# A change to a kernel

A Trainium2 kernel in Tile for eight cores. Each change is traced through the code before it is run; then its result is given, and at the end why.

## The reference

~~~python
import numpy as np
import jax
import jax.numpy as jnp
def _softmax(x, axis=-1):
    return jax.nn.softmax(x, axis=axis)
def _gelu(x):
    return jax.nn.gelu(x, approximate=True)
def _silu(x):
    return jax.nn.silu(x)
def _sigmoid(x):
    return jax.nn.sigmoid(x)
def _layernorm(x, axis=-1, eps=1e-5):
    m = jnp.mean(x, axis=axis, keepdims=True)
    v = jnp.var(x, axis=axis, keepdims=True)
    return (x - m) / jnp.sqrt(v + eps)
def _scatter_add(tgt, idx, src, axis=0):
    return tgt.at[idx].add(src)
def _segment_sum(src, seg, n):
    return jax.ops.segment_sum(src, seg, n)
kernel_name = 'mk_conv_preact_d1_conv_nhwc768_8fdda3'
def setup_float32(seed: int = 0):
    np.random.seed(seed)
    _w = jnp.asarray
    def _rec_inputs():
        import jax
        import jax.numpy as jnp
        _gk = jax.random.key(0)
        x = 7.572e-06 + 1 * jax.random.normal(jax.random.fold_in(_gk, 1), (64, 14, 14, 768), jnp.float32)
        return x
    x = _rec_inputs()
    def _L0_conv_setup():
        import jax, jax.numpy as jnp
        import numpy as np
        B, H, W = (64, 14, 14)
        DIM, NH, LORA = (768, 12, 4)
        HD = DIM // NH
        key = jax.random.key(0)
        ks = jax.random.split(key, 12)
        s = 0.02
        return {'x': jax.random.normal(ks[0], (B, H, W, DIM), dtype=jnp.float32), 'qkv_w': jax.random.normal(ks[1], (3 * DIM, DIM), dtype=jnp.float32) * s, 'qkv_b': jax.random.normal(ks[2], (3 * DIM,), dtype=jnp.float32) * s, 'proj_w': jax.random.normal(ks[3], (DIM, DIM), dtype=jnp.float32) * s, 'proj_b': jax.random.normal(ks[4], (DIM,), dtype=jnp.float32) * s, 'la_q': jax.random.normal(ks[5], (LORA, DIM), dtype=jnp.float32) * s, 'lb_q': jax.random.normal(ks[6], (DIM, LORA), dtype=jnp.float32) * s, 'la_v': jax.random.normal(ks[7], (LORA, DIM), dtype=jnp.float32) * s, 'lb_v': jax.random.normal(ks[8], (DIM, LORA), dtype=jnp.float32) * s, 'rel_pos_h': jax.random.normal(ks[9], (2 * H - 1, HD), dtype=jnp.float32) * s, 'rel_pos_w': jax.random.normal(ks[10], (2 * W - 1, HD), dtype=jnp.float32) * s}
    _L0_conv_all = _L0_conv_setup()
    _L0_conv_in = {k: v for k, v in _L0_conv_all.items() if k in ('qkv_w', 'qkv_b', 'proj_w', 'proj_b', 'la_q', 'lb_q', 'la_v', 'lb_v', 'rel_pos_h', 'rel_pos_w', )}
    del _L0_conv_all
    return {
        "x": x,
        "L0_conv_qkv_w": _L0_conv_in["qkv_w"],
        "L0_conv_qkv_b": _L0_conv_in["qkv_b"],
        "L0_conv_proj_w": _L0_conv_in["proj_w"],
        "L0_conv_proj_b": _L0_conv_in["proj_b"],
        "L0_conv_la_q": _L0_conv_in["la_q"],
        "L0_conv_lb_q": _L0_conv_in["lb_q"],
        "L0_conv_la_v": _L0_conv_in["la_v"],
        "L0_conv_lb_v": _L0_conv_in["lb_v"],
        "L0_conv_rel_pos_h": _L0_conv_in["rel_pos_h"],
        "L0_conv_rel_pos_w": _L0_conv_in["rel_pos_w"],
    }
def reference_float32(x, L0_conv_qkv_w, L0_conv_qkv_b, L0_conv_proj_w, L0_conv_proj_b, L0_conv_la_q, L0_conv_lb_q, L0_conv_la_v, L0_conv_lb_v, L0_conv_rel_pos_h, L0_conv_rel_pos_w):
    import jax
    import jax.numpy as jnp
    def _L0_conv_ref(x, qkv_w, qkv_b, proj_w, proj_b, la_q, lb_q, la_v, lb_v, rel_pos_h, rel_pos_w):
        import jax, jax.numpy as jnp
        import numpy as np
        B, H, W = (64, 14, 14)
        DIM, NH, LORA = (768, 12, 4)
        HD = DIM // NH
        b, h, w, c = x.shape
        nh, hd = (NH, c // NH)
        scale = hd ** (-0.5)
        qkv = x @ qkv_w.T + qkv_b
        new_q = x @ la_q.T @ lb_q.T
        new_v = x @ la_v.T @ lb_v.T
        qkv = qkv.at[..., :c].add(new_q)
        qkv = qkv.at[..., 2 * c:].add(new_v)
        qkv = qkv.reshape(b, h * w, 3, nh, hd).transpose(2, 0, 3, 1, 4)
        qkv = qkv.reshape(3, b * nh, h * w, hd)
        q, k, v = (qkv[0], qkv[1], qkv[2])
        attn = jnp.einsum('bqd,bkd->bqk', q * scale, k)
        idx_h = jnp.arange(h)[:, None] - jnp.arange(h)[None, :] + (h - 1)
        idx_w = jnp.arange(w)[:, None] - jnp.arange(w)[None, :] + (w - 1)
        Rh = rel_pos_h[idx_h]
        Rw = rel_pos_w[idx_w]
        r_q = q.reshape(b * nh, h, w, hd)
        rel_h = jnp.einsum('bhwc,hkc->bhwk', r_q, Rh)
        rel_w = jnp.einsum('bhwc,wkc->bhwk', r_q, Rw)
        attn = (attn.reshape(b * nh, h, w, h, w) + rel_h[:, :, :, :, None] + rel_w[:, :, :, None, :]).reshape(b * nh, h * w, h * w)
        attn = jax.nn.softmax(attn, axis=-1)
        out = jnp.einsum('bqk,bkd->bqd', attn, v)
        out = out.reshape(b, nh, h, w, hd).transpose(0, 2, 3, 1, 4).reshape(b, h, w, c)
        return out @ proj_w.T + proj_b
    def _gn(v, G=32, eps=1e-5):
        B_, H_, W_, C_ = v.shape
        g = v.reshape(B_, H_, W_, G, C_ // G)
        m = jnp.mean(g, axis=(1, 2, 4), keepdims=True)
        s = jnp.var(g, axis=(1, 2, 4), keepdims=True)
        return ((g - m) / jnp.sqrt(s + eps)).reshape(v.shape)
    def _ln_c(v, eps=1e-6):
        m = jnp.mean(v, axis=-1, keepdims=True)
        s = jnp.var(v, axis=-1, keepdims=True)
        return (v - m) / jnp.sqrt(s + eps)
    def _ln_t(v, eps=1e-5):
        m = jnp.mean(v, axis=-1, keepdims=True)
        s = jnp.var(v, axis=-1, keepdims=True)
        return (v - m) / jnp.sqrt(s + eps)
    def _to_tokens(v):
        B_, H_, W_, C_ = v.shape
        return v.reshape(B_, H_ * W_, C_)
    def _from_tokens(t, like):
        return t.reshape(like.shape)
    x = x + _L0_conv_ref(_gn(x), L0_conv_qkv_w, L0_conv_qkv_b, L0_conv_proj_w, L0_conv_proj_b, L0_conv_la_q, L0_conv_lb_q, L0_conv_la_v, L0_conv_lb_v, L0_conv_rel_pos_h, L0_conv_rel_pos_w)
    return x
_drawn_inputs = setup_float32
def setup_float32(seed=0):
    import zlib
    import numpy as np
    out = dict(_drawn_inputs(seed))
    spreads = {}
    factors = {'L0_conv_qkv_b': 5.121,
     'L0_conv_proj_b': 2.778,
     'L0_conv_la_q': 8.0,
     'L0_conv_lb_q': 8.0,
     'L0_conv_la_v': 8.0,
     'L0_conv_lb_v': 8.0,
     'L0_conv_rel_pos_h': 8.0,
     'L0_conv_rel_pos_w': 8.0}
    for name, (base, spread) in spreads.items():
        noise = np.random.default_rng([zlib.crc32(name.encode()), seed]).standard_normal(out[name].shape)
        drawn = base * np.exp(spread * noise) if base else spread * noise
        out[name] = jnp.asarray(drawn.astype(out[name].dtype))
    for name, factor in factors.items():
        out[name] = (out[name] * factor).astype(out[name].dtype)
    return out
def setup_inputs():
    return {k: jnp.asarray(v).astype(jnp.bfloat16) for k, v in setup_float32(0).items()}
def reference(**inputs):
    out = reference_float32(**{k: v.astype(jnp.float32) for k, v in inputs.items()})
    return jax.tree.map(lambda v: v.astype(jnp.bfloat16), out)
~~~

## The kernel

This version passes the check below. Parts that the changes do not touch are left out, as marked.

~~~python
import ml_dtypes
import numpy as np
import concourse.bass as bass
import concourse.tile as tile
from concourse import mybir
from concourse.replica_groups import get_cc_xor_peer_info
BF = mybir.dt.bfloat16
F32 = mybir.dt.float32
ALU = mybir.AluOpType
ACTF = mybir.ActivationFunctionType
P = 128
D = 768
NC = 6
NH = 12
HD = 64
T = 196
NI = 8
NT = NI * T
NJ = 13
N_CORES = 8
EPS = 1e-5
RC_LO, RC_HI = 2.0 ** -64, 2.0 ** 100
def input_shard_spec():
    return {}
START = [j * P for j in range(11)] + [NT - T, NT - T + P, NT]
NLAND = 9
PIECES = [(j, 0, D) for j in range(9)] + [(j, h * D // 2, (h + 1) * D // 2) for j in range(9, 13) for h in range(2)]
V_START = list(range(T, NT, P)) + [NT]
V_UNITS = (4, 4, 4, 3, 3, 4, 0)
G = 96
NV = 3
def rows_of(j):
    return START[j + 1] - START[j]
def kernel(tc, ins, outs):
    nc = tc.nc
    x = ins["x"]
    out = outs[0]
    xf = x[:, :, :, :].rearrange("b h w c -> (b h w) c")
    of = out[:, :, :, :].rearrange("b h w c -> (b h w) c")
    ident_np = np.eye(P, dtype=np.float32)
# ... lines 41 to 59 left out
    land = nc.dram_tensor("land", [N_CORES - 1, START[NLAND], D], BF)
    with (
        tc.tile_pool(name="const", bufs=1) as const,
        tc.tile_pool(name="big", bufs=1) as big,
        tc.tile_pool(name="work", bufs=2) as work,
        tc.tile_pool(name="ps_mm", bufs=6, space=bass.MemoryType.PSUM) as ps_mm,
        tc.tile_pool(name="ps_po", bufs=2, space=bass.MemoryType.PSUM) as ps_po,
    ):
        def mm(name="mm"):
            return ps_mm.tile([P, 512], F32, tag="mm", name=name)
        xs = big.tile([P, NJ, D], BF, name="xs")
        wq = ins["L0_conv_qkv_w"]
        wp = ins["L0_conv_proj_w"]
        cst = const.tile([P, P + 27 + T], BF, name="cst")
        ident, rev_b, oh_f = cst[:, :P], cst[:, P : P + 27], cst[:, P + 27 :]
        def load_x(eng, j0, j1):
            if j1 - j0 == 1:
                n = rows_of(j0)
                eng.dma_start(out=xs[:n, j0, :], in_=xf[bass.ds(pid * NT + START[j0], n), :])
            else:
                eng.dma_start(out=xs[:, j0:j1, :],
                              in_=xf[bass.ds(pid * NT + START[j0], (j1 - j0) * P), :].rearrange("(j p) c -> p j c", p=P))
        aoT = big.tile([P, NC, NT], BF, name="aoT")
        spare = big.tile([P, 14 * D], BF, name="spare")
        land2 = big.tile([P, 2, N_CORES - 1, D], BF, name="land2")
        land3 = spare[:].rearrange("p (a r c) -> p a r c", a=2, r=7)
        wpT = big.tile([P, NC, D], BF, name="wpT")
        rhs_l = wpT[:].rearrange("p f c -> p (f c)")[:, : 2 * D].rearrange("p (a k j) -> p a k j", a=2, k=8)
        raw0 = aoT[:].rearrange("p c t -> p (c t)")[:, : 11 * D].rearrange("p (k c) -> p k c", k=11)
        raw1 = land2[:].rearrange("p a r c -> p (a r) c")
        q_raw, v_raw, k_raw = raw0[: G + 4, 0:8], raw1[: G + 4, 0:8], [raw0[:, 8:11], raw1[:, 8:11]]
        def load_rows(eng, src, o, t):
            eng.dma_start(out=t, in_=src[o : o + 384, :].rearrange("(k p) c -> p k c", p=P))
        def load_lora(eng, raw, o, h):
            eng.dma_start(out=raw[4:, 4 * h : 4 * h + 4], in_=wq[o + h * 384 : o + (h + 1) * 384, :].rearrange("(k p) c -> p k c", p=G))
        p_raw = [spare[:, 3 * h * D : 3 * (h + 1) * D].rearrange("p (k c) -> p k c", k=3) for h in range(2)]
        lb = const.tile([P, 2, NC, 4], BF, name="lb")
        relp = const.tile([P, 2, 2, HD], BF, name="relp")
        brow = const.tile([18, P], BF, name="brow")
        gm_s = const.tile([P, NC, 32], F32, name="gm_s")
        gt_s = const.tile([32, NC, P], BF, name="gt_s")
        pb_row = const.tile([P, D], BF, name="pb_row")
        vb_row = const.tile([P, D], BF, name="vb_row")
        rcs = const.tile([P, 2, NI, 2, 6], F32, name="rcs")
        good = const.tile([P, 2], F32, name="good")
        peer_good = const.tile([P, N_CORES - 1, 2], F32, name="peer_good")
        nc.gpsimd.memset(rcs[:, 1], 1.0)
        nc.gpsimd.memset(peer_good[:], 1.0)
        wT = big.tile([P, NC, 3 * D], BF, name="wT")
        zero = wT[:, NC - 1, 3 * D - 512 :]
        nc.vector.memset(zero, 0.0)
        nc.vector.memset(relp[:], 0.0)
        with tc.manual_schedule(engines={mybir.EngineType.SP, mybir.EngineType.Activation}):
            nc.sync.dma_start(out=cst[:], in_=d_cst[:, :])
            nc.scalar.dma_start(out=lb[:, 0], in_=ins["L0_conv_lb_q"][:, :].rearrange("(c p) r -> p c r", p=P))
            pid = nc.sync.partition_id()
            load_rows(nc.scalar, wq, D, k_raw[0])
            nc.scalar.dma_start(out=q_raw[0:4], in_=ins["L0_conv_la_q"][:, None, :].broadcast_to([4, 8, D]))
            load_x(nc.sync, 0, 2)
            load_lora(nc.sync, q_raw, 0, 0)
            nc.sync.dma_start(out=gm_s[:], in_=d_gm[:, :].rearrange("p (c g) -> p c g", c=NC))
            nc.sync.dma_start(out=gt_s[:], in_=d_gt[:, :].rearrange("g (c p) -> g c p", c=NC))
            load_lora(nc.sync, q_raw, 0, 1)
            nc.sync.dma_start(out=brow[:], in_=ins["L0_conv_qkv_b"][:].rearrange("(o p) -> o p", p=P))
            load_rows(nc.sync, wq, D + 384, k_raw[1])
            for a, nm in enumerate(("L0_conv_rel_pos_h", "L0_conv_rel_pos_w")):
                nc.sync.dma_start(out=relp[:27, a], in_=ins[nm][:, None, :].broadcast_to([27, 2, HD]))
            nc.sync.dma_start(out=lb[:, 1], in_=ins["L0_conv_lb_v"][:, :].rearrange("(c p) r -> p c r", p=P))
            nc.sync.dma_start(out=v_raw[0:4], in_=ins["L0_conv_la_v"][:, None, :].broadcast_to([4, 8, D]))
            load_lora(nc.sync, v_raw, 2 * D, 0)
            load_x(nc.sync, 2, 5)
            load_lora(nc.sync, v_raw, 2 * D, 1)
            nc.sync.dma_start(out=vb_row[:], in_=ins["L0_conv_qkv_b"][2 * D :].rearrange("(a c) -> a c", a=1).broadcast_to([P, D]))
            load_x(nc.sync, 5, 7)
            load_x(nc.sync, 7, 10)
            for j in range(10, NJ):
                load_x(nc.sync, j, j + 1)
            for h in range(2):
                load_rows(nc.sync, wp, h * 384, p_raw[h])
            nc.sync.dma_start(out=pb_row[:], in_=ins["L0_conv_proj_b"][:].rearrange("(a c) -> a c", a=1).broadcast_to([P, D]))
        bias_f = const.tile([P, 18], F32, name="bias_f")
        def bias_cols():
            ps = ps_mm.tile([P, 18], BF, tag="mm", name="bq_ps")
            nc.tensor.transpose(ps[:], brow[:], ident[:18, :18])
            nc.vector.tensor_copy(bias_f[:, 0:6], ps[:, 0:6])
            nc.vector.tensor_scalar(bias_f[:, 6:12], ps[:, 6:12], 0.125, None, ALU.mult)
        mhalf = const.tile([32, NI], F32, name="mhalf")
        nc.vector.memset(mhalf[:], -0.5)
        Ka = [big.tile([P, NC, 2, T], BF, name=f"Ka{b}") for b in range(2)]
        Va = [big.tile([98, 2, NH, 65], BF, name=f"Va{b}") for b in range(NV)]
        Vt = [big.tile([P, NH, 65], BF, name=f"Vt{b}") for b in range(3)]
        def one_hot(b):
            for lo, e in ((64, 0), (0, 1)):
                nc.gpsimd.tensor_copy(
                    Ka[b][lo : lo + 64, :, e, :],
                    oh_f[lo : lo + 64, None, :].broadcast_to([64, NC, T]),
                )
        xT = big.tile([P, NC, NT], BF, name="xT")
        def transpose_x(j):
            n = rows_of(j)
            ps = ps_mm.tile([P, NC, P], BF, tag="mm", name="xt_ps")
            for c in range(NC):
                nc.tensor.transpose(ps[:, c, :n], xs[:n, j, c * P : (c + 1) * P], ident[:n, :n])
            if j == 1:
                nc.vector.tensor_copy(xT[:, :, START[j] : START[j] + n], ps[:, :, :n])
            else:
                nc.scalar.copy(xT[:, :, START[j] : START[j] + n], ps[:, :, :n])
        def group_norm(i0, n, eng, tag=None):
            tag = i0 if tag is None else tag
            st = const.tile([P, NC, n, 6], F32, name=f"gn_st{tag}")
            for i in range(n):
                with tc.high_priority(offset=400):
                    for c in range(NC):
                        t0 = (i0 + i) * T
                        nc.vector.bn_stats(out=st[:, c, i, :], in_=xT[:, c, t0 : t0 + T])
                yield
            with tc.high_priority(offset=400):
                s6 = st[:].rearrange("p c i (h s) -> p (c i) h s", h=2)
                ex = const.tile([P, NC, n, 2, 2], F32, name=f"gn_ex{tag}")
                ef = ex[:].rearrange("p c i h s -> p (c i) h s")
                sq = const.tile([P, NC * n, 2], F32, name=f"gn_sq{tag}")
                nc.vector.tensor_tensor(sq[:], s6[:, :, :, 1], s6[:, :, :, 1], ALU.mult)
                nc.vector.tensor_copy(ef[:, :, :, 0], s6[:, :, :, 1])
                nc.vector.scalar_tensor_tensor(ef[:, :, :, 1], s6[:, :, :, 2], 1.0 / 98.0, sq[:], ALU.mult, ALU.add)
                gp = mm("gn_ps")
                for c in range(NC):
                    nc.tensor.matmul(gp[:32, : n * 4], gm_s[:, c, :], ex[:, c].rearrange("p i h s -> p (i h s)"),
                                     start=(c == 0), stop=(c == NC - 1))
                ms = const.tile([32, n, 2], F32, name=f"gn_ms{tag}")
                gv = gp[:32, : n * 4].rearrange("p (i h s) -> p i h s", h=2, s=2)
                m1 = const.tile([32, n, 2], F32, name=f"gn_m1{tag}")
                nc.vector.tensor_copy(m1[:], gv[:, :, 0])
                nc.vector.tensor_tensor(ms[:], gv[:, :, 1], m1[:], ALU.add)
                m2 = const.tile([32, n], F32, name=f"gn_m2{tag}")
                nc.vector.tensor_tensor(m2[:], ms[:, :, 0], ms[:, :, 0], ALU.mult)
                v = const.tile([32, n], F32, name=f"gn_v{tag}")
                nc.vector.scalar_tensor_tensor(v[:], ms[:, :, 1], EPS, m2[:], ALU.add, ALU.subtract)
                ab = const.tile([32, n, 2], F32, name=f"gn_ab{tag}")
                nc.gpsimd.tensor_tensor(ab[:, :, 0], v[:], mhalf[:, :n], ALU.pow)
                nc.vector.scalar_tensor_tensor(ab[:, :, 1], ms[:, :, 0], -1.0, ab[:, :, 0], ALU.mult, ALU.mult)
                ah = const.tile([32, 2, n, 2], BF, name=f"gn_ah{tag}")
                nc.vector.tensor_copy(ah[:, 0], ab[:])
                nc.vector.tensor_tensor(ah[:, 1], ab[:], ah[:, 0], ALU.subtract)
            yield
            with tc.high_priority(offset=400):
                bp = mm("gn_bp")
                for c in range(NC):
                    for m in range(2):
                        nc.tensor.matmul(bp[:, c * n * 2 : (c + 1) * n * 2], gt_s[:, c, :], ah[:, m].rearrange("p i s -> p (i s)"),
                                         start=(m == 0), stop=(m == 1))
                sb = const.tile([P, NC, n, 2], F32, name=f"gn_sb{tag}")
                nc.vector.tensor_copy(sb[:].rearrange("p c i s -> p (c i s)"), bp[:, : NC * n * 2])
            for i in range(n):
                for c in range(NC):
                    xc = xT[:, c, (i0 + i) * T : (i0 + i + 1) * T]
                    e = eng(i, c)
                    if e is nc.scalar:
                        nc.scalar.activation(xc, xc, ACTF.Identity, bias=sb[:, c, i, 1:2], scale=sb[:, c, i, 0:1])
                    else:
                        e.tensor_scalar(xc, xc, sb[:, c, i, 0:1], sb[:, c, i, 1:2], ALU.mult, ALU.add)
        def lora_rhs(a):
            ps = ps_mm.tile([P, NC, P], BF, tag="mm", name="lb_ps")
            for c in range(NC):
                nc.tensor.transpose(ps[:4, c, :], lb[:, a, c, :], ident)
            nc.vector.tensor_copy(rhs_l[:4, a].rearrange("p k j -> p (k j)"), ps[:4].rearrange("r c p -> r (c p)"))
        def evac_w(act, out_w, ps, scale):
            if act:
                nc.scalar.mul(out_w, ps, 1.0 if scale is None else scale)
            else:
                nc.vector.tensor_scalar(out_w, ps, 1.0 if scale is None else scale, None, ALU.mult)
        def prep_w(raw, dst, base, scale=None, cs=range(NC), act=lambda c: c % 2 == 0):
            for c in cs:
                ps = mm("w_ps")
                for k in range(3):
                    nc.tensor.matmul(ps[:, k * P : (k + 1) * P], raw[:, k, c * P : (c + 1) * P], ident, start=(k == 0), stop=(k == 2))
                evac_w(act(c), dst[:, c, base : base + 384], ps[:, :384], scale)
        def prep_lora(raw, a, base, h, cs=range(NC), act=lambda c: c % 2 == 0):
            for c in cs:
                ps = mm("w_ps")
                for k in range(4):
                    nc.tensor.matmul(ps[:, k * G : (k + 1) * G], raw[:, 4 * h + k, c * P : (c + 1) * P], rhs_l[: G + 4, a, 4 * h + k],
                                     start=(k == 0), stop=(k == 3))
                evac_w(act(c), wT[:, c, base + h * 384 : base + (h + 1) * 384], ps[:, :384], None)
        relT = const.tile([P, 2, 27], BF, name="relT")
        rst = const.tile([P, 2, 14, 32], BF, name="rst")
        def rel_setup():
            for a in range(2):
                ps = mm("rel_ps")
                nc.tensor.matmul(ps[:, :27], relp[:, a].rearrange("p d c -> p (d c)"), rev_b, start=True, stop=True)
                nc.vector.tensor_copy(relT[:, a, :], ps[:, :27])
            for a in range(2):
                for u in range(14):
                    s = 13 - u
                    nc.gpsimd.tensor_copy(rst[0:64, a, u, 0:14], relT[0:64, a, s : s + 14])
                    nc.gpsimd.tensor_copy(rst[64:128, a, u, 14:28], relT[64:128, a, s : s + 14])
        def qk_unit(i, o2):
            b, Qf = i % 2, Qf_of[i]
            ps = mm("qk_ps")
            pv = ps[:, : 2 * T].rearrange("p (o t) -> p o t", o=2)
            for d in range(2):
                oc = 2 * o2 + d
                for c in range(NC):
                    nc.tensor.matmul(pv[:, d], wT[:, c, oc * P : (oc + 1) * P], xT[:, c, i * T : (i + 1) * T], start=(c == 0), stop=(c == NC - 1))
            for d in range(2):
                oc = 2 * o2 + d
                if o2 < 3:
                    nc.scalar.activation(Qf[:, oc, :], pv[:, d], ACTF.Identity, bias=bias_f[:, oc : oc + 1])
                else:
                    nc.scalar.activation(Ka[b][0:64, oc - 6, 0, :], pv[0:64, d], ACTF.Identity, bias=bias_f[0:64, oc : oc + 1])
            if o2 < 3:
                cs = slice(2 * o2, 2 * o2 + 2)
                nc.vector.tensor_copy(Qa_of[i][0:64, 0, cs, :], Qf[0:64, cs, :])
                nc.vector.tensor_copy(Qa_of[i][64:128, 1, cs, :], Qf[64:128, cs, :])
            else:
                nc.vector.tensor_tensor(Ka[b][64:128, 2 * o2 - 6 : 2 * o2 - 4, 1, :], pv[64:128],
                                        bias_f[64:128, 2 * o2 : 2 * o2 + 2, None].broadcast_to([64, 2, T]), ALU.add)
        def v_chunk(j, n):
            t0, m = V_START[j], V_START[j + 1] - V_START[j]
            ps = mm("v_ps")
            for c in range(NC):
                nc.tensor.matmul(ps[:m, :384], xT[:, c, t0 : t0 + m], wT[:, c, 2 * D + n * 384 : 2 * D + (n + 1) * 384],
                                 start=(c == 0), stop=(c == NC - 1))
            nc.vector.tensor_tensor(Vt[j % 3][:m, n * 6 : (n + 1) * 6, 0:64], ps[:m, :384].rearrange("p (h d) -> p h d", h=6),
                                    vb_row[:m, n * 384 : (n + 1) * 384].rearrange("p (h d) -> p h d", h=6), ALU.add)
        def v_send(j):
            t0, t1 = V_START[j : j + 2]
            while t0 < t1:
                b, r = t0 // 98, t0 % 98
                n = min(t1 - t0, 98 - r)
                p0 = t0 - V_START[j]
                nc.sync.dma_start(out=Va[b // 2 % NV][r : r + n, b % 2], in_=Vt[j % 3][p0 : p0 + n])
                t0 += n
        def v_unit(i, k, n):
            t0 = i * T + k * 98
            ps = mm("v_ps")
            for c in range(NC):
                nc.tensor.matmul(ps[:98, :384], xT[:, c, t0 : t0 + 98], wT[:, c, 2 * D + n * 384 : 2 * D + (n + 1) * 384],
                                 start=(c == 0), stop=(c == NC - 1))
            nc.vector.tensor_tensor(Va[i % NV][:, k, n * 6 : (n + 1) * 6, 0:64], ps[:98, :384].rearrange("p (h d) -> p h d", h=6),
                                    vb_row[:98, n * 384 : (n + 1) * 384].rearrange("p (h d) -> p h d", h=6), ALU.add)
        def rel_unit(i, parts=(0, 1)):
            Qa = Qa_of[i]
            r4 = Qf_of[i][:].rearrange("p c (h w) -> p c h w", h=14)
            pss = {b: mm("rl_ps") for b in parts}
            for b in parts:
                gs = range(2 if b else 4)
                o4 = pss[b][:, : 2 * T].rearrange("p (c h w) -> p c h w", c=2, h=14)
                for u in range(14):
                    for g in gs:
                        c = 4 * b + g // 2 * 2
                        rows, cs, a = slice(32 * g, 32 * g + 32), slice(c, c + 2), g % 2
                        o, r = (o4[rows, :, :, u], r4[:, cs, :, u]) if a else (o4[rows, :, u, :], r4[:, cs, u, :])
                        nc.tensor.matmul(o, rst[:, a, u, :], r, start=(u == 0), stop=(u == 13), skip_group_check=True, tile_position=(0, 32 * g))
            for h in [h for h in range(3) if h // 2 in parts]:
                src = pss[h // 2][64 * (h % 2) : 64 * (h % 2) + 64, : 2 * T].rearrange("p (c t) -> p c t", c=2)
                nc.vector.tensor_copy(Qa[0:64, 1, 2 * h : 2 * h + 2, :], src)
                nc.scalar.copy(Qa[64:128, 0, 2 * h : 2 * h + 2, :], src)
        QC = ((0, 128), (128, 68))
        def s_unit(i, cc):
            b, Qa = i % 2, Qa_of[i]
            pts = []
            for e in range(2):
                st = mm("st")
                for k in range(2):
                    nc.tensor.matmul(st[:98, k * T : (k + 1) * T], Ka[b][:, cc, e, k * 98 : (k + 1) * 98], Qa[:, e, cc, :], start=True, stop=True)
                pt = work.tile([98, 2, T], BF, name="pt", bufs=6)
                nc.scalar.activation(pt[:].rearrange("p k t -> p (k t)"), st[:98, : 2 * T], ACTF.Exp)
                pts.append(pt)
            return pts
        def s_part(i, cc, qc):
            q0, qn = QC[qc]
            b, Qa = i % 2, Qa_of[i]
            st = mm("st")
            pv = work.tile([98, 2, 2, qn], BF, name=f"ptq{qc}", bufs=6 if qc else 3)[:]
            for e in range(2):
                for k in range(2):
                    m = (e * 2 + k) * qn
                    nc.tensor.matmul(st[:98, m : m + qn], Ka[b][:, cc, e, k * 98 : (k + 1) * 98], Qa[:, e, cc, q0 : q0 + qn], start=True, stop=True)
            nc.scalar.activation(pv.rearrange("p e k t -> p (e k t)"), st[:98, : 4 * qn], ACTF.Exp)
            return pv
        def pv_part(i, cc, pv, po, qc):
            qn = QC[qc][1]
            for e in range(2):
                hh = (cc % 3) * 2 + e
                for k in range(2):
                    nc.tensor.matmul(po[:qn, hh * 65 : (hh + 1) * 65], pv[:, e, k, :],
                                     Va[i % NV][:, k, cc * 2 + e, :], start=(k == 0), stop=(k == 1))
        def pv_unit(i, cc, pts, po):
            for e in range(2):
                hh = (cc % 3) * 2 + e
                for qc, (q0, qn) in enumerate(QC):
                    for k in range(2):
                        nc.tensor.matmul(po[qc][:qn, hh * 65 : (hh + 1) * 65], pts[e][:, k, q0 : q0 + qn],
                                         Va[i % NV][:, k, cc * 2 + e, :], start=(k == 0), stop=(k == 1))
        def norm_part(po, half, ao, qc, i):
            qn = QC[qc][1]
            pv = po[:qn, :390].rearrange("p (h d) -> p h d", h=6)
            if i is None:
                rc = work.tile([P, 6], F32, name="rc", bufs=2)[:qn, :, None]
            else:
                rc = rcs[:qn, qc, i, half, :, None]
            nc.vector.reciprocal(rc, pv[:, :, 64:65])
            nc.vector.tensor_tensor(ao[:qn, qc, half * 384 : (half + 1) * 384].rearrange("p (h d) -> p h d", h=6),
                                    pv[:, :, 0:64], rc.broadcast_to([qn, 6, 64]), ALU.mult)
        def norm_unit(po, half, ao, i):
            for qc in range(2):
                norm_part(po[qc], half, ao, qc, i)
        def guard_part(k):
            r = rcs[:].rearrange("p q i h s -> p (q i h s)")
            r = r[:, -12:] if k else r[:, :-12]
            w = r.shape[1]
            lo = work.tile([P, 2 * NI * 12], F32, name="g_lo", bufs=1)
            nc.vector.tensor_scalar(lo[:, :w], r, RC_LO, None, ALU.is_ge)
            nc.vector.scalar_tensor_tensor(lo[:, :w], r, RC_HI, lo[:, :w], ALU.is_le, ALU.mult)
            nc.vector.tensor_reduce(good[:, k : k + 1], lo[:, :w], mybir.AxisListType.X, ALU.min)
        def at_unit(i, half, ao, qcs=(0, 1)):
            ps = ps_mm.tile([P, 3, T], BF, tag="mm", name="at_ps")
            lo, hi = QC[qcs[0]][0], sum(QC[qcs[-1]])
            for f in range(3):
                for qc in qcs:
                    q0, qn = QC[qc]
                    nc.tensor.transpose(ps[:, f, q0 : q0 + qn], ao[:qn, qc, half * 384 + f * P : half * 384 + (f + 1) * P], ident[:qn, :qn])
            nc.vector.tensor_copy(aoT[:, half * 3 : (half + 1) * 3, i * T + lo : i * T + hi], ps[:, :, lo:hi])
        def proj_unit(j, h):
            n = rows_of(j)
            ps = mm("pr_ps")
            for f in range(NC):
                nc.tensor.matmul(ps[:n, :384], aoT[:, f, START[j] : START[j] + n], wpT[:, f, h * 384 : (h + 1) * 384],
                                 start=(f == 0), stop=(f == NC - 1))
            nc.vector.tensor_tensor(xs[:n, j, h * 384 : (h + 1) * 384], ps[:n, :384], xs[:n, j, h * 384 : (h + 1) * 384], ALU.add)
        def add_bias(j):
            n = rows_of(j)
            nc.gpsimd.tensor_tensor(xs[:n, j, :], xs[:n, j, :], pb_row[:n, :], ALU.add)
        Qa_of, Qf_of = {}, {}
        def new_q(i):
            Qa_of[i] = big.tile([P, 2, NC, T], BF, name="Qa", tag="Qa", bufs=2)
            Qf_of[i] = big.tile([P, NC, T], BF, name="Qf", tag="Qf", bufs=1)
        def qk_units(i, lo, hi):
            return [lambda o=o: qk_unit(i, o) for o in range(lo, hi)]
        def rel_units(i):
            return [lambda: rel_unit(i)]
        def v_units(i, n):
            return [lambda k=k: v_unit(i, k, n) for k in range(2)]
        v_stream = [(j, n) for j in range(len(V_START) - 1) for n in range(2)]
        def v_run():
            j, n = v_stream.pop(0)
            v_chunk(j, n)
            if n:
                sends.append(j)
        def front_steps(i):
            q, k = qk_units(i, 0, 3), qk_units(i, 3, 5)
            v = [v_run] * V_UNITS[i - 1] if i else v_units(0, 0)
            if i == NI - 1:
                return [[lambda: new_q(i), q[0]], [], [], [q[1]], [lambda: rel_unit(i, (0,))], [k[0]]]
            if i > 4:
                return [[lambda: new_q(i), q[0]], [q[1]], [q[2]], [k[0]] + v[:2], [lambda: rel_unit(i)] + v[2:3], [k[1]] + v[3:]]
            n = -(-len(v) // 4)
            return [[lambda: new_q(i), q[0]], [q[1]] + v[:n], [q[2]] + v[n : 2 * n], [k[0], lambda: rel_unit(i)] + v[2 * n : 3 * n], [k[1]] + v[3 * n :], []]
        def own_steps(i):
            return [qk_units(i, 5, 6)] + ([v_units(0, 1)[:1], v_units(0, 1)[1:]] if i == 0 else [[], []]) + [[], [], []]
        sends = []
        ordered = tc.manual_schedule(engines={mybir.EngineType.PE, mybir.EngineType.Pool})
        ordered.__enter__()
        wm = mm("warm")
        for _ in range(6):
            nc.tensor.matmul(wm[:], zero[:, :P], zero, start=True, stop=True)
        all_act = lambda c: True
        for a in range(2):
            nc.gpsimd.tensor_copy(rhs_l[:, a], ident[:, None, 4 : G + 4].broadcast_to([P, 8, G]))
        lora_rhs(0)
        nc.gpsimd.memset(rst[:], 0.0)
        prep_w(k_raw[0], wT, D, 0.125, range(0, 2), all_act)
        gn = group_norm(0, 1, lambda i, c: nc.scalar if c % 3 == 2 else nc.vector)
        transpose_x(0)
        transpose_x(1)
        next(gn)
        prep_w(k_raw[0], wT, D, 0.125, range(2, 6), all_act)
        prep_lora(q_raw, 0, 0, 0, act=all_act)
        next(gn)
        bias_cols()
        rel_setup()
        lora_rhs(1)
        prep_lora(q_raw, 0, 0, 1)
        next(gn, None)
        one_hot(0)
        nc.gpsimd.memset(Va[0][:, :, :, 64:65], 1.0)
        one_hot(1)
        for b in range(3):
            nc.gpsimd.memset(Vt[b][:, :, 64:65], 1.0)
        first = qk_units(0, 0, 3) + qk_units(0, 3, 4) + rel_units(0) + qk_units(0, 4, 5) + v_units(0, 0)
        prep_w(k_raw[1], wT, D + 384, 0.125)
        new_q(0)
        for f in first[:2]:
            f()
        gn = group_norm(1, 2, lambda i, c: nc.gpsimd if i else nc.scalar if c % 3 == 2 else nc.vector)
        transpose_x(2)
        transpose_x(3)
        next(gn)
        transpose_x(4)
        next(gn)
        for f in first[2:5]:
            f()
        prep_lora(v_raw, 1, 2 * D, 0, act=lambda c: c != 3)
        next(gn)
        for f in first[5:7]:
            f()
        prep_lora(v_raw, 1, 2 * D, 1, range(0, 4), act=lambda c: c != 3)
        next(gn, None)
        prep_lora(v_raw, 1, 2 * D, 1, range(4, 6), act=lambda c: c == 4)
        first[7]()
        gn_a = group_norm(3, 2, lambda i, c: nc.gpsimd if i else nc.vector)
        gn_b = group_norm(5, 3, lambda i, c: nc.gpsimd if i else nc.vector)
        def rest(i, k):
            if i > 2:
                return
            for j in (((5, 6), (7,), (), (), (), ()), ((8,), (9, 10), (11, 12), (), (), ()), ((),) * 6)[i][k]:
                transpose_x(j)
            if (i, k) in ((0, 1), (0, 2), (0, 3), (0, 5)):
                next(gn_a, None)
            if (i, k) in ((1, 1), (1, 2), (1, 3), (1, 5), (2, 1)):
                next(gn_b, None)
            if (i, k) in ((1, 2), (1, 3)):
                prep_w(p_raw[k - 2], wpT, (k - 2) * 384)
            if (i, k) == (0, 5):
                for j in range(5):
                    add_bias(j)
            if (i, k) == (1, 5):
                for j in range(5, NJ):
                    add_bias(j)
# ... lines 489 to 492 left out
        def advance():
            nonlocal prev, turn
            for f in turn:
                f()
            turn = []
            for f, t in prev:
                f()
                turn += t
            prev = []
        for i in range(NI - 1):
# ... lines 503 to 505 left out
            ao = work.tile([P, 2, D], BF, name="ao")
            for cc in range(NC):
                if cc % 3 == 0:
                    po = [ps_po.tile([P, 512], F32, tag="po", name="po") for _ in range(2)]
                pts = s_unit(i, cc)
                advance()
                prev.append((lambda a=(i, cc, pts, po): pv_unit(*a), []))
                if cc % 3 == 2:
                    prev.append((lambda a=(po, cc // 3, ao, i): norm_unit(*a), [lambda a=(i, cc // 3, ao): at_unit(*a)]))
                rest(i, cc)
                for j in sends:
# ... lines 517 to 520 left out
                if cc >= (5 if i == 1 else 1):
# ... lines 522 to 524 left out
                    del hold[:n]
            while done_j < NJ and START[done_j + 1] <= (i + 1) * T:
                hold += [lambda j=done_j, h=h: proj_unit(j, h) for h in range(2)]
                done_j += 1
        i = NI - 1
        p11 = [lambda h=h: proj_unit(NJ - 2, h) for h in range(2)]
        fill = [qk_units(i, 4, 5), hold[:2], [lambda: rel_unit(i, (1,))] + qk_units(i, 5, 6), hold[2:3], [], []]
        qk_unit(i, 2)
        ao = work.tile([P, 2, D], BF, name="ao")
        po2 = {}
        pts0, pts1 = [], []
        def pv_range(qc, cc):
            if cc % 3 == 0:
                po2[qc] = ps_po.tile([P, 512], F32, tag="po", name="po")
            pv_part(i, cc, (pts0, pts1)[qc][cc], po2[qc], qc)
            if cc % 3 == 2:
                norm_part(po2[qc], cc // 3, ao, qc, i)
# ... lines 542 to 567 left out
        def land_s(j):
            return (land2 if j < NLAND + 2 else land3)[:, (j - NLAND) % 2]
        eng = [mybir.EngineType.Pool, mybir.EngineType.SP]
# ... lines 571 to 602 left out
        one = const.tile([P, 1], F32, name="one")
        nc.gpsimd.memset(one[:], 1.0)
        both = const.tile([P, 2], F32, name="both")
# ... lines 606 to 610 left out
        bad = const.tile([1, 1], mybir.dt.int32, name="bad")
        nc.vector.tensor_scalar(bad[:], gps[:1, :1], P - 0.5, None, ALU.is_lt)
        redo = nc.values_load(bad[:1, :1], min_val=0, max_val=1)
        def safe_image(t):
            for qc, (q0, qn) in enumerate(QC):
                nc.sync.dma_start(out=xs[:qn, qc, :], in_=xf[bass.ds(t * T + q0, qn), :])
                ps = ps_mm.tile([P, NC, P], BF, tag="mm", name="xt_ps")
# ... lines 618 to 626 left out
            ao = work.tile([P, 2, D], BF, name="ao")
            for half in range(2):
                po = [ps_po.tile([P, 512], F32, tag="po", name="po") for _ in range(2)]
                for cc in range(half * 3, half * 3 + 3):
                    pts = []
                    for e in range(2):
                        tp = ps_mm.tile([P, 2, T], BF, tag="mm", name="tp_ps")
                        for q0, qn in QC:
                            sp = mm("sp")
                            nc.tensor.matmul(sp[:qn, :T], Qa_of[0][:, e, cc, q0 : q0 + qn], Ka[0][:, cc, e, :], start=True, stop=True)
                            nm = work.tile([P, 1], F32, name="nm")
                            nc.vector.tensor_reduce(nm[:qn], sp[:qn, :T], mybir.AxisListType.X, ALU.max, negate=True)
                            pq = work.tile([P, T], BF, name="pq")
# ... lines 640 to 642 left out
                        pt = work.tile([98, 2, T], BF, name="pt", bufs=6)
# ... lines 644 to 660 left out
~~~

## The check

Each version is built for the chip and then run in the instruction-level simulator with its race detector on. The run must end, and the outputs must be finite and agree with the reference within bounds. A version can fail by a data race, a semaphore race, a deadlock, NaN or inf, wrong values, a read of memory that it has not written, or a refusal by the build. The simulator fills memory that was never written with NaN and refuses most reads of bytes that still belong to an earlier tile. Tile gives a tile its slot at its first write; tiles of one tag take their slots in the order in which the code first writes them, while other ready work may be reordered; a deadlock over slots is found when the kernel is built.

## Change 1, to the kernel above

~~~diff
--- before.py
+++ after.py
@@ -68,6 +68,7 @@
         def mm(name="mm"):
             return ps_mm.tile([P, 512], F32, tag="mm", name=name)
         xs = big.tile([P, NJ, D], BF, name="xs")
+        xT = big.tile([P, NC, NT], BF, name="xT")
         wq = ins["L0_conv_qkv_w"]
         wp = ins["L0_conv_proj_w"]
         cst = const.tile([P, P + 27 + T], BF, name="cst")
@@ -84,15 +85,11 @@
         land2 = big.tile([P, 2, N_CORES - 1, D], BF, name="land2")
         land3 = spare[:].rearrange("p (a r c) -> p a r c", a=2, r=7)
         wpT = big.tile([P, NC, D], BF, name="wpT")
-        rhs_l = wpT[:].rearrange("p f c -> p (f c)")[:, : 2 * D].rearrange("p (a k j) -> p a k j", a=2, k=8)
-        raw0 = aoT[:].rearrange("p c t -> p (c t)")[:, : 11 * D].rearrange("p (k c) -> p k c", k=11)
-        raw1 = land2[:].rearrange("p a r c -> p (a r) c")
-        q_raw, v_raw, k_raw = raw0[: G + 4, 0:8], raw1[: G + 4, 0:8], [raw0[:, 8:11], raw1[:, 8:11]]
-        def load_rows(eng, src, o, t):
-            eng.dma_start(out=t, in_=src[o : o + 384, :].rearrange("(k p) c -> p k c", p=P))
+        rhs_l = spare[:, : 2 * D].rearrange("p (a k j) -> p a k j", a=2, k=8)
+        q_raw = aoT[:].rearrange("p c t -> p (c t)")[: G + 4, : 8 * D].rearrange("p (k c) -> p k c", k=8)
+        v_raw = land2[:].rearrange("p a r c -> p (a r) c")[: G + 4, 0:8]
         def load_lora(eng, raw, o, h):
             eng.dma_start(out=raw[4:, 4 * h : 4 * h + 4], in_=wq[o + h * 384 : o + (h + 1) * 384, :].rearrange("(k p) c -> p k c", p=G))
-        p_raw = [spare[:, 3 * h * D : 3 * (h + 1) * D].rearrange("p (k c) -> p k c", k=3) for h in range(2)]
         lb = const.tile([P, 2, NC, 4], BF, name="lb")
         relp = const.tile([P, 2, 2, HD], BF, name="relp")
         brow = const.tile([18, P], BF, name="brow")
@@ -113,29 +110,30 @@
             nc.sync.dma_start(out=cst[:], in_=d_cst[:, :])
             nc.scalar.dma_start(out=lb[:, 0], in_=ins["L0_conv_lb_q"][:, :].rearrange("(c p) r -> p c r", p=P))
             pid = nc.sync.partition_id()
-            load_rows(nc.scalar, wq, D, k_raw[0])
             nc.scalar.dma_start(out=q_raw[0:4], in_=ins["L0_conv_la_q"][:, None, :].broadcast_to([4, 8, D]))
             load_x(nc.sync, 0, 2)
-            load_lora(nc.sync, q_raw, 0, 0)
+            load_lora(nc.scalar, q_raw, 0, 0)
             nc.sync.dma_start(out=gm_s[:], in_=d_gm[:, :].rearrange("p (c g) -> p c g", c=NC))
             nc.sync.dma_start(out=gt_s[:], in_=d_gt[:, :].rearrange("g (c p) -> g c p", c=NC))
             load_lora(nc.sync, q_raw, 0, 1)
             nc.sync.dma_start(out=brow[:], in_=ins["L0_conv_qkv_b"][:].rearrange("(o p) -> o p", p=P))
-            load_rows(nc.sync, wq, D + 384, k_raw[1])
+            for h in range(2):
+                nc.sync.dma_start_transpose(out=wT[:, :, D + h * 384 : D + (h + 1) * 384], in_=wq[D + h * 384 : D + (h + 1) * 384, :])
             for a, nm in enumerate(("L0_conv_rel_pos_h", "L0_conv_rel_pos_w")):
                 nc.sync.dma_start(out=relp[:27, a], in_=ins[nm][:, None, :].broadcast_to([27, 2, HD]))
             nc.sync.dma_start(out=lb[:, 1], in_=ins["L0_conv_lb_v"][:, :].rearrange("(c p) r -> p c r", p=P))
             nc.sync.dma_start(out=v_raw[0:4], in_=ins["L0_conv_la_v"][:, None, :].broadcast_to([4, 8, D]))
             load_lora(nc.sync, v_raw, 2 * D, 0)
-            load_x(nc.sync, 2, 5)
+            nc.sync.dma_start_transpose(out=xT[:, :, START[2] : START[5]], in_=xf[bass.ds(pid * NT + START[2], START[5] - START[2]), :])
             load_lora(nc.sync, v_raw, 2 * D, 1)
             nc.sync.dma_start(out=vb_row[:], in_=ins["L0_conv_qkv_b"][2 * D :].rearrange("(a c) -> a c", a=1).broadcast_to([P, D]))
-            load_x(nc.sync, 5, 7)
-            load_x(nc.sync, 7, 10)
+            for t0, t1 in ((START[5], 992), (992, NT)):
+                nc.sync.dma_start_transpose(out=xT[:, :, t0:t1], in_=xf[bass.ds(pid * NT + t0, t1 - t0), :])
+            for j in (2, 4, 6, 8):
+                load_x(nc.sync, j, j + 2)
             for j in range(10, NJ):
                 load_x(nc.sync, j, j + 1)
-            for h in range(2):
-                load_rows(nc.sync, wp, h * 384, p_raw[h])
+            nc.sync.dma_start_transpose(out=wpT[:], in_=wp[:, :])
             nc.sync.dma_start(out=pb_row[:], in_=ins["L0_conv_proj_b"][:].rearrange("(a c) -> a c", a=1).broadcast_to([P, D]))
         bias_f = const.tile([P, 18], F32, name="bias_f")
         def bias_cols():
@@ -154,13 +152,12 @@
                     Ka[b][lo : lo + 64, :, e, :],
                     oh_f[lo : lo + 64, None, :].broadcast_to([64, NC, T]),
                 )
-        xT = big.tile([P, NC, NT], BF, name="xT")
         def transpose_x(j):
             n = rows_of(j)
             ps = ps_mm.tile([P, NC, P], BF, tag="mm", name="xt_ps")
             for c in range(NC):
                 nc.tensor.transpose(ps[:, c, :n], xs[:n, j, c * P : (c + 1) * P], ident[:n, :n])
-            if j == 1:
+            if j:
                 nc.vector.tensor_copy(xT[:, :, START[j] : START[j] + n], ps[:, :, :n])
             else:
                 nc.scalar.copy(xT[:, :, START[j] : START[j] + n], ps[:, :, :n])
@@ -227,12 +224,6 @@
                 nc.scalar.mul(out_w, ps, 1.0 if scale is None else scale)
             else:
                 nc.vector.tensor_scalar(out_w, ps, 1.0 if scale is None else scale, None, ALU.mult)
-        def prep_w(raw, dst, base, scale=None, cs=range(NC), act=lambda c: c % 2 == 0):
-            for c in cs:
-                ps = mm("w_ps")
-                for k in range(3):
-                    nc.tensor.matmul(ps[:, k * P : (k + 1) * P], raw[:, k, c * P : (c + 1) * P], ident, start=(k == 0), stop=(k == 2))
-                evac_w(act(c), dst[:, c, base : base + 384], ps[:, :384], scale)
         def prep_lora(raw, a, base, h, cs=range(NC), act=lambda c: c % 2 == 0):
             for c in cs:
                 ps = mm("w_ps")
@@ -265,14 +256,14 @@
                 if o2 < 3:
                     nc.scalar.activation(Qf[:, oc, :], pv[:, d], ACTF.Identity, bias=bias_f[:, oc : oc + 1])
                 else:
-                    nc.scalar.activation(Ka[b][0:64, oc - 6, 0, :], pv[0:64, d], ACTF.Identity, bias=bias_f[0:64, oc : oc + 1])
+                    nc.scalar.activation(Ka[b][0:64, oc - 6, 0, :], pv[0:64, d], ACTF.Identity, bias=bias_f[0:64, oc : oc + 1], scale=0.125)
             if o2 < 3:
                 cs = slice(2 * o2, 2 * o2 + 2)
                 nc.vector.tensor_copy(Qa_of[i][0:64, 0, cs, :], Qf[0:64, cs, :])
                 nc.vector.tensor_copy(Qa_of[i][64:128, 1, cs, :], Qf[64:128, cs, :])
             else:
-                nc.vector.tensor_tensor(Ka[b][64:128, 2 * o2 - 6 : 2 * o2 - 4, 1, :], pv[64:128],
-                                        bias_f[64:128, 2 * o2 : 2 * o2 + 2, None].broadcast_to([64, 2, T]), ALU.add)
+                nc.vector.scalar_tensor_tensor(Ka[b][64:128, 2 * o2 - 6 : 2 * o2 - 4, 1, :], pv[64:128], 0.125,
+                                               bias_f[64:128, 2 * o2 : 2 * o2 + 2, None].broadcast_to([64, 2, T]), ALU.mult, ALU.add)
         def v_chunk(j, n):
             t0, m = V_START[j], V_START[j + 1] - V_START[j]
             ps = mm("v_ps")
@@ -428,58 +419,47 @@
             nc.gpsimd.tensor_copy(rhs_l[:, a], ident[:, None, 4 : G + 4].broadcast_to([P, 8, G]))
         lora_rhs(0)
         nc.gpsimd.memset(rst[:], 0.0)
-        prep_w(k_raw[0], wT, D, 0.125, range(0, 2), all_act)
         gn = group_norm(0, 1, lambda i, c: nc.scalar if c % 3 == 2 else nc.vector)
         transpose_x(0)
         transpose_x(1)
         next(gn)
-        prep_w(k_raw[0], wT, D, 0.125, range(2, 6), all_act)
         prep_lora(q_raw, 0, 0, 0, act=all_act)
         next(gn)
+        prep_lora(q_raw, 0, 0, 1, act=all_act)
         bias_cols()
+        next(gn, None)
         rel_setup()
         lora_rhs(1)
-        prep_lora(q_raw, 0, 0, 1)
-        next(gn, None)
         one_hot(0)
         nc.gpsimd.memset(Va[0][:, :, :, 64:65], 1.0)
         one_hot(1)
         for b in range(3):
             nc.gpsimd.memset(Vt[b][:, :, 64:65], 1.0)
         first = qk_units(0, 0, 3) + qk_units(0, 3, 4) + rel_units(0) + qk_units(0, 4, 5) + v_units(0, 0)
-        prep_w(k_raw[1], wT, D + 384, 0.125)
         new_q(0)
-        for f in first[:2]:
+        for f in first[:4]:
             f()
         gn = group_norm(1, 2, lambda i, c: nc.gpsimd if i else nc.scalar if c % 3 == 2 else nc.vector)
-        transpose_x(2)
-        transpose_x(3)
+        prep_lora(v_raw, 1, 2 * D, 0, act=lambda c: c % 3)
+        first[4]()
         next(gn)
-        transpose_x(4)
+        first[5]()
+        first[6]()
         next(gn)
-        for f in first[2:5]:
-            f()
-        prep_lora(v_raw, 1, 2 * D, 0, act=lambda c: c != 3)
+        first[7]()
+        prep_lora(v_raw, 1, 2 * D, 1, range(0, 4), act=lambda c: c % 3)
         next(gn)
-        for f in first[5:7]:
-            f()
-        prep_lora(v_raw, 1, 2 * D, 1, range(0, 4), act=lambda c: c != 3)
+        prep_lora(v_raw, 1, 2 * D, 1, range(4, 6), act=lambda c: c == 4)
         next(gn, None)
-        prep_lora(v_raw, 1, 2 * D, 1, range(4, 6), act=lambda c: c == 4)
-        first[7]()
         gn_a = group_norm(3, 2, lambda i, c: nc.gpsimd if i else nc.vector)
         gn_b = group_norm(5, 3, lambda i, c: nc.gpsimd if i else nc.vector)
         def rest(i, k):
             if i > 2:
                 return
-            for j in (((5, 6), (7,), (), (), (), ()), ((8,), (9, 10), (11, 12), (), (), ()), ((),) * 6)[i][k]:
-                transpose_x(j)
             if (i, k) in ((0, 1), (0, 2), (0, 3), (0, 5)):
                 next(gn_a, None)
             if (i, k) in ((1, 1), (1, 2), (1, 3), (1, 5), (2, 1)):
                 next(gn_b, None)
-            if (i, k) in ((1, 2), (1, 3)):
-                prep_w(p_raw[k - 2], wpT, (k - 2) * 384)
             if (i, k) == (0, 5):
                 for j in range(5):
                     add_bias(j)
~~~

### Trace

1. The hunks, in order.
   - `xT` is declared right after `xs` (same pool, shape and tag); its old declaration goes.
   - `rhs_l` moves from `wpT` to `spare[:, : 2 * D]`. `q_raw` is the first 8*D of `aoT` and `v_raw` is rows 0:8 of `land2`. `k_raw`, `p_raw` and `load_rows` go.
   - DMA list: the first q LoRA load moves to the ACT queue. K columns of `wT`, tokens 256 to 1568 of `xT`, and all of `wpT` arrive by `dma_start_transpose` on SP. `load_x` for j=2..9 goes in pairs.
   - `transpose_x`: `if j == 1` becomes `if j`.
   - `prep_w` goes.
   - `qk_unit`: the factor 0.125 is applied at K evacuation.
   - The prologue is reordered, with `transpose_x` and `prep_w` calls removed there and in `rest`.

2. Layout of the transposed weights. The removed `prep_w` multiplied `raw[:, k, c * P : (c + 1) * P]` by `ident`, so `wT[p, c, D + h*384 + r]` held `wq[D + h*384 + r, c*128 + p]`. The new call takes an input of [384, 768] and an output of [128, 6, 384]. Read as column = c*128 + p, it gives the same placement. For `wpT`, input [768, 768] and output [128, 6, 768] match `raw` over both halves. Does the builder split the 768 columns as (c p)? The Trainium skill does not say how a 3-D output is read; 6*128 = 768 in chunk-major order is the natural reading. This stays a residual risk.

3. Legality of the transposes. The Trainium skill's DMA page asks for HWDGE, an SBUF destination, a 2-byte dtype, a partition count that is a multiple of 16, and 32-byte alignment.
   - Row counts are 384, 384, 384 (256 to 640), 352 (640 to 992), 576 (992 to 1568) and 768: 24, 24, 24, 22, 36 and 48 times 16.
   - `xT` offsets are 512, 1280 and 1984 bytes = 16, 40 and 62 times 32; the chunk stride 3136 = 98*32.
   - `wT` offsets are 1536 and 2304 bytes with stride 4608; `wpT` stride is 1536. All are multiples of 32.
   The uneven 992 is what makes both last counts legal. The source of the x transposes has the register offset `pid * NT`, with `pid` from `nc.sync`, and the calls are on `nc.sync`.

4. Do two transposing streams run at once? Every `dma_start_transpose` is issued from `nc.sync`; the ACT queue carries only `lb`, `la_q` and one `load_lora`, all plain copies. That is a single stream. The same page warns about transposes beside remote writes. The sends are in left-out lines, but they send projected tokens, after the transposes' data has been consumed on the sending core, and Tile orders sends after transposes. What one core's skew does to another is not visible here.

5. Coverage of `xT`. `transpose_x(0)` and `transpose_x(1)` write tokens 0 to 256. DMA writes 256 to 640, 640 to 992 and 992 to 1568, without gap or overlap.
   - Image 0 (0 to 196) uses only the PE part.
   - Images 1 and 2 (196 to 588) use PE tokens to 256 and the first DMA.
   - Images 3 and 4 (588 to 980) lie in the first two DMAs.
   - Image 5 (980 to 1176) straddles 992; images 6 and 7 end at 1568.
   The DMAs are emitted before every `bn_stats`, so each read has a tracked producer, and the in-place normalisation comes after it. `xT` is now declared before the DMA block, so the name exists.

6. `transpose_x` itself: j=0 still goes to ACT and j=1 to DVE. No other call is printed, so the wider condition changes nothing. `xs` rows for both come from `load_x(nc.sync, 0, 2)`.

7. `xs` coverage: j=0,1, pairs (2,4), (4,6), (6,8), (8,10), then 10, 11, 12. Each paired index has 128 rows, since START[10] = 1280. `add_bias(j)` for 0..4 at (0,5) and 5..12 at (1,5) follow these in code order, as does `proj_unit`.

8. Scale of K. Formerly the weights had 0.125 and `bias_f[:, 6:12]` was already scaled. Is the bias now scaled twice? ScalarE computes `func(scale * in + bias)`, so the result is 0.125*xW + 0.125*b. On DVE the ops are `ALU.mult, ALU.add`: (pv * 0.125) + bias, the same. Power-of-two scaling leaves weight rounding unchanged. Q stays unscaled, as before, and rel terms use `Qf`. Operands: one PSUM tensor, one SBUF tensor on partitions 64:128, bf16 output to SBUF at 64:128; one PSUM input only, which VectorE allows. Shapes [64, 2, T] agree.

9. `rhs_l` in `spare`: 2*768 = 1536 = 2*8*96, so j = G = 96 still. Pool writes both `a` on all partitions, then `lora_rhs(a)` overwrites rows 0:4, then `prep_lora` reads rows 0:100. What else touches `spare`? `land3`, only for late j >= 11. Previously `p_raw` was loaded there and read at (1,2) and (1,3); the last reader is now earlier. `wpT` now has only the DMA as its writer, so its load has no WAR against `rhs_l`, and `proj_unit` reads it afterwards.

10. `q_raw` takes 6144 of 9408 elements of a row of `aoT`. Rows 0:4 come from `la_q` and rows 4:100 from `load_lora`, h=0 on ACT and h=1 on SP. `at_unit` overwrites `aoT` after these reads. `v_raw` keeps its old bytes in `land2`; its readers stay in the prologue. The arrival protocol for `land2` is left out and cannot be judged; the K user of `land2` is gone.

11. Does `zero` collide with the K transposes? `zero` is columns 1792:2304 of chunk 5, and K ends at 1536. The flat range ends at 13056 while `zero` starts at 13312. It is rewritten only by `prep_lora` for V, after the warm matmuls.

12. Generators. `group_norm(0, 1)` has one stats yield and one after the combine, then the tail: three nexts, and three remain. `group_norm(1, 2)` needs four: next, next, next, `next(gn, None)`, all present. `gn_a` has four and `gn_b` five, unchanged.

13. Prologue order. `first` = q0, q1, q2, k3, rel, k4, v0, v1.
   - `first[:4]` follows both q `prep_lora` calls, `bias_cols`, the tail of gn, `one_hot` and `new_q(0)`.
   - `first[4]` reads `rst`, filled by `rel_setup`.
   - `first[6]` and `first[7]` read V columns 2D to 2D+384, filled by `prep_lora(v_raw, 1, 2 * D, 0, ...)` after `lora_rhs(1)`.
   - `v_units(0, 1)` come later, after both h=1 parts.
   All eight entries run once.

14. Is there a slot or queue cycle? At most two `mm` tiles are open at once (`rel_unit`) against six slots, and each but the `warm` tile, which nothing reads, has an evacuator that waits on nothing later. Pool order is rhs copies, memset, pow, `rel_setup` copies, `one_hot` with the `Va` and `Vt` memsets, then the second pow. The PE `bp` matmul waits on that pow, which waits on `gp`, earlier on PE. The SP transposes write bytes with no earlier user, so their own writes do not wait on compute. No cycle forms.

15. `safe_image` is partly left out; its printed lines use `Ka[0]` and `Qa_of[0]`. Whether the hidden lines reach K through `qk_unit` cannot be seen, and nothing printed calls the removed helpers. Space: nothing is added, all tiles keep their size.

16. Weighing. Names, coverage, scaling, yield counts and transpose alignment all close. The riskiest new access is the x transpose with a register source offset and 352 rows into a 3-D slice of `xT`; `for t0, t1 in ((START[5], 992), (992, NT))` keeps it a multiple of 16 rows and 32 bytes. What remains is a builder limit on such transposes or their meaning. The forecast is a pass.

Verdict before the run: it passes the check (chance of passing: 82 in 100).

### Result

The version passed the check.

## Why change 1 passed

A near version gave wrong values:

~~~text
AssertionError: relative error 8.025091e-01 > 2e-2
assert 0.8025090625785635 < 0.02
~~~

From that version to this one (the hunks that bear on the fault; 8 others are left out):

~~~diff
--- before.py
+++ after.py
@@ -86,10 +86,7 @@
         land3 = spare[:].rearrange("p (a r c) -> p a r c", a=2, r=7)
         wpT = big.tile([P, NC, D], BF, name="wpT")
-        rhs_l = wpT[:].rearrange("p f c -> p (f c)")[:, : 2 * D].rearrange("p (a k j) -> p a k j", a=2, k=8)
-        raw0 = aoT[:].rearrange("p c t -> p (c t)")[:, : 11 * D].rearrange("p (k c) -> p k c", k=11)
-        raw1 = land2[:].rearrange("p a r c -> p (a r) c")
-        q_raw, v_raw, k_raw = raw0[: G + 4, 0:8], raw1[: G + 4, 0:8], [raw0[:, 8:11], raw1[:, 8:11]]
-        def load_rows(eng, src, o, t):
-            eng.dma_start(out=t, in_=src[o : o + 384, :].rearrange("(k p) c -> p k c", p=P))
+        rhs_l = spare[:, : 2 * D].rearrange("p (a k j) -> p a k j", a=2, k=8)
+        q_raw = aoT[:].rearrange("p c t -> p (c t)")[: G + 4, : 8 * D].rearrange("p (k c) -> p k c", k=8)
+        v_raw = land2[:].rearrange("p a r c -> p (a r) c")[: G + 4, 0:8]
         def load_lora(eng, raw, o, h):
             eng.dma_start(out=raw[4:, 4 * h : 4 * h + 4], in_=wq[o + h * 384 : o + (h + 1) * 384, :].rearrange("(k p) c -> p k c", p=G))
~~~

The easiest place to break is the scratch that `rhs_l` occupies. Tile orders conflicting accesses in program order, so the last writer in code order owns the bytes. In the kernel before the change, `rhs_l` lay in `wpT`. That was safe because `prep_w(p_raw[k - 2], wpT, ...)` filled `wpT` at (1, 2) and (1, 3), after the last `prep_lora`.

Change 1 fills `wpT` by `nc.sync.dma_start_transpose(out=wpT[:], in_=wp[:, :])`, emitted in the load block before `nc.gpsimd.tensor_copy(rhs_l[:, a], ...)`. The line `rhs_l = spare[:, : 2 * D]` keeps this right: once `p_raw` is gone, `spare` has no user besides `land3` late in the kernel.

The near version kept `rhs_l` in `wpT[...][:, : 2 * D]`. The line that defines `p_raw` is on neither side of the hunk, although the kernel before the change has it right after `load_lora`. So the near version no longer staged `wp` through `p_raw` for a late fill; that its `wpT` already came from the early transposed load is read from this, since its load block is not printed. The identity copies and `lora_rhs` then overwrote 1536 elements per partition, chunks f = 0 and 1 of the six that `proj_unit` contracts. Every access is properly ordered and the values are finite, so no race or NaN appears, only `relative error 8.025091e-01 > 2e-2`. The message names no tensor; the cause follows from the code's write order. The other printed differences drop `k_raw` and `load_rows`, the staging of the K weights, and leave `q_raw` and `v_raw` on the same bytes; the eight hunks left out cannot be judged here. The deciding rule comes from the code.

The trace in hindsight. The forecast was right. Step 9 decided it: it quoted the move of `rhs_l`, counted 2*768 = 2*8*96, found only `land3` left in `spare`, and noted that "`wpT` now has only the DMA as its writer". It framed this as a missing WAR and did not say that the overwrite would destroy weights already loaded. Recounting found one false reason, in step 3: the split at 992 is not what makes the last two row counts legal. The whole range from 640 to 1568 is 928 = 58*16 rows, and a split at 1024 would give 384 and 544 rows, also multiples of 16. The counts 352 and 576 are legal, so the conclusion stands. The pass settles, for the builder and simulator, step 2's doubt about the chunk-major 3-D output and step 16's about the register-offset source. Step 4 on sends and remote writes, step 10 on `land2` and step 15 on `safe_image` rested on left-out lines; behaviour of transposes beside remote writes on a chip was not run.

To carry over. When a late on-chip fill of a buffer becomes an early DMA in the load block, list every scratch view of that buffer and check in program order that none is written after the new load.
